# A change to a kernel

A Trainium2 kernel in raw Bass. Each change is traced through the code before it is run; then its result is given, and at the end why.

## The inputs

From the reference program:

~~~python
kernel_name = 'mk_decoder_postln_d2_seqx_r8_5cd9e2'
~~~

The reference program's inputs, by name, type and shape:

~~~text
x: float32 [32, 64, 128]
ctx_1024: float32 [32, 64, 128]
L0_attn_ln1_g: float32 [128]
L0_attn_ln1_b: float32 [128]
L0_attn_ln2_g: float32 [128]
L0_attn_ln2_b: float32 [128]
L0_attn_W1: float32 [128, 512]
L0_attn_b1: float32 [512]
L0_attn_W2: float32 [512, 128]
L0_attn_b2: float32 [128]
L0_xattn_Wq: float32 [128, 128]
L0_xattn_bq: float32 [128]
L0_xattn_Wk: float32 [128, 128]
L0_xattn_bk: float32 [128]
L0_xattn_Wv: float32 [128, 128]
L0_xattn_bv: float32 [128]
L0_xattn_Wo: float32 [128, 128]
L0_xattn_bo: float32 [128]
L0_ffn_wg: float32 [128, 8]
L0_ffn_w1: float32 [8, 128, 512]
L0_ffn_b1: float32 [8, 512]
L0_ffn_w2: float32 [8, 512, 128]
L0_ffn_b2: float32 [8, 128]
L1_attn_W_write: float32 [128, 128]
L1_attn_W_read: float32 [128, 128]
L1_attn_decay: float32 []
L1_attn_log_alpha: float32 []
L1_xattn_w: float32 [128]
L1_xattn_u: float32 [128]
L1_ffn_attention_mask: float32 [4, 1, 512, 512]
L1_ffn_position_ids: int32 [4, 512]
L1_ffn_router_w: float32 [128, 1]
L1_ffn_router_b: float32 [1]
L1_ffn_wq: float32 [128, 128]
L1_ffn_wk: float32 [128, 128]
L1_ffn_wv: float32 [128, 128]
L1_ffn_wo: float32 [128, 128]
L1_ffn_w1: float32 [128, 512]
L1_ffn_w2: float32 [512, 128]
L1_ffn_ln1: float32 [128]
L1_ffn_ln2: float32 [128]
~~~

## The kernel

This version passes the check below. Parts that the changes do not touch are left out, as marked.

~~~python
from contextlib import ExitStack
import numpy as np
import concourse.bass as bass
from concourse import mybir
F32 = mybir.dt.float32
BF16 = mybir.dt.bfloat16
I32 = mybir.dt.int32
U32 = mybir.dt.uint32
ALU = mybir.AluOpType
ACT = mybir.ActivationFunctionType
AX = mybir.AxisListType.X
B, S, D = 32, 64, 128
T = B * S
P = 128
NT = T // P
NQ = NT // 4
H, HD = 16, 8
# ... lines 18 to 23 left out
LN_EPS = 1e-5
RMS_EPS = 1e-6
# ... lines 26 to 29 left out
NS = B // BPS
BT = NT // NS
# ... lines 32 to 74 left out
    at, cols = {}, []
# ... lines 76 to 80 left out
        at[name] = (n, a.shape[1])
# ... lines 82 to 85 left out
def build(nc, io):
    with ExitStack() as ctx:
        def sb(name, shape, dt=F32):
            return ctx.enter_context(nc.sbuf_tensor(name, [P] + shape, dt))
        def sem(name):
            return ctx.enter_context(nc.semaphore(name))
        x_tok = sb("x_tok", [NT, D])
        x_side = sb("x_side", [NT, D])
        work = sb("work", [NT, D])
        xT0 = sb("xT0", [T + 1])
        xT = xT0[:, 1:T + 1]
        ctxT = sb("ctxT", [T])
# ... lines 98 to 102 left out
        probs = sb("probs", [2, H * S])
# ... lines 104 to 111 left out
        mv = sb("mv", [NT, 2])
        var_e = sb("var_e", [NT])
        rstd = sb("rstd", [NT])
        neg_half = sb("neg_half", [NT])
# ... lines 116 to 129 left out
        mb1 = sb("mb1", [E, FC])
        mb2 = sb("mb2", [E, D])
        hT = sb("hT", [2, FC, 512])
        hT_flat = hT[:, :, :, :].rearrange("p a f n -> p (a f n)")
        wcomb = sb("wcomb", [4 * P])
# ... lines 135 to 141 stand in the diff
        fw1 = sb("fw1", [F])
        fw2 = sb("fw2", [FC, D])
        slots_x = sb("slots_x", [2, NS, D])
        slot_x0, slot_x = slots_x[:, 0], slots_x[:, 1]
        wq_own = slots_x[:, :, :, :].rearrange("p a g d -> p (a g) d")
        slot_wp = sb("slot_wp", [5 * NS])
        out_row = sb("out_row", [NS], I32)
        slot_mask = sb("slot_mask", [NS, S])
        slot_s = sb("slot_s", [8])
        slot_angle = sb("slot_angle", [2, NS, 4])
# ... lines 152 to 158 stand in the diff
        room_bf = sb("room_bf", [TOPK * NT, E], BF16)
        rank_row = sb("rank_row", [TOPK * NT], BF16)
        rank_hot = scratch[:, :].bitcast(BF16).rearrange("p (n r) -> p n r", r=P)
        slot_hot = probs[:, 0].bitcast(BF16).rearrange("p (n e c) -> p n e c", e=E, c=2 * CT)
        token_rows = nc.dram_tensor("token_rows", (T, D), F32, kind="Internal").ap()
# ... lines 164 to 168 left out
        def fetched(k, t):
            return x_side[:, t] if k == 0 else k_comp[:, t].rearrange("p g s -> p (g s)")
        with_b2 = routing[:, :].rearrange("p (t d) -> p t d", d=D)
        def route(name, n):
            return routing[:, ROUTE[name]:ROUTE[name] + n]
        sel_pad = mw1[:, 0]
        def sel(t, own=False):
            at = 2 * KEEP * (t % 2) if own else 0
            return sel_pad[:, t * 4 * KEEP + at:t * 4 * KEEP + at + (2 * KEEP if own else 4 * KEEP)]
# ... lines 178 to 203 left out
        def seqs(ap):
            return ap.rearrange("p (b s) -> p b s", s=S)
        def rec_b(q, i):
            return hT[:, q % 2, i]
        def con_at(name):
            a, n = CONST_AT[name]
            return con[:, a:a + n]
        ident = con_at("ident")
# ... lines 212 to 216 left out
        bank = ctx.enter_context(nc.psum_tensor("bank", [P, 8, 512], F32))
# ... lines 218 to 231 left out
        def names(stage, *what):
            return {n: sem(f"{stage}_{n}") for n in what}
        class Chain:
            def __init__(self, eng, s):
                self.eng, self.s, self.n = eng, s, 0
            def mark(self, ins):
                self.n += 1
                ins.then_inc(self.s, 1)
                return self.n
            def wait(self, n):
                self.eng.wait_ge(self.s, n)
            def __call__(self, ins):
                self.wait(self.mark(ins))
# ... lines 245 to 247 left out
        ATT = ("spread", "scores", "shifted", "exp", "transposed", "evacuated", "weighted", "taken", "max", "pad")
        att = {s: names(s, *ATT[:n]) for s, n in (("self", len(ATT) - 2), ("cross", len(ATT)), ("slots", len(ATT) - 2))}
        att["self"]["seeded"], att["cross"]["seeded"] = sem("self_seeded"), sem("cross_seeded")
        LNS = ("stats", "rstd", "y", "yT", "yT_out")
        norm_sems = names("norm", *LNS)
        ln = {s: {**norm_sems, "tiles": NT * i, "quads": NQ * i}
              for i, s in enumerate(("ln1", "ln3", "ln4", "ln5", "ln8"))}
        ln["ln2"] = {**names("norm2", "stats", "rstd"), "tiles": 0, "quads": 0}
        for s in ("ln6", "ln7"):
            ln[s] = {**names(s, *LNS), "tiles": 0, "quads": 0}
        ln["ln1"]["banks"] = ln["ln3"]["banks"] = (7,)
        ln["ln5"]["banks"], ln["ln6"]["banks"], ln["ln7"]["banks"] = (3,), (4,), (5,)
# ... lines 260 to 262 left out
        s_side, s_shift = sem("s_side"), sem("s_shift")
        s_kv, s_q, s_v_free, s_k_free, s_q_free = (sem(n) for n in ("s_kv", "s_q", "s_v_free", "s_k_free", "s_q_free"))
        s_oT, s_oTs, s_wo = sem("s_oT"), sem("s_oTs"), sem("s_wo")
        s_r = names("route", "logits", "chosen", "ranks", "gap", "exp", "slots", "rows", "hot", "found")
        s_moe = names("experts", "zeroed", "stored", "turned", "xT", "out")
# ... lines 268 to 274 stand in the diff
        RG_B = ((0, 0), (0, 1), (1, 0), (1, 1))
        QUERY_BANKS = ((2, 3), (5, 7), (6, 7), (7, 6))
        def rows_of(rg, b):
            at = 64 * rg + 32 * b
            return slice(at, at + 32)
# ... lines 280 to 283 left out
        def att_spread(pool, s, n, before=None, after=None, mult=nc.gpsimd.tensor_tensor, first=0):
            hm = con_at("head_of_row")[:, None, :, None].to_broadcast([P, 2, HG, S])
            for i in range(first, n):
# ... lines 287 to 290 left out
                mult(k_heads[:, i % 2], k_comp[:, i, :, None, :].to_broadcast([P, 2, HG, S]),
# ... lines 292 to 294 left out
        def att_pe(pe, s, n, mask_lhs, mask_of, seed, have_q=None, have_v=None, beside=None, also=None, emptied=None, turned_first=(), later=None, fill=(0, 0, 0)):
# ... lines 296 to 316 left out
            def turn(i):
                pe.wait_ge(s["exp"], i + 1)
# ... lines 319 to 324 left out
            def weigh(i):
# ... lines 326 to 328 left out
                if i >= 2:
                    pe.wait_ge(s["taken"], i - 1)
# ... lines 331 to 358 left out
        def att_act(act, s, n, pad, beside=None, also=None, mask=None):
# ... lines 360 to 364 left out
            for i in range(n):
                if i >= 1:
                    evac(i - 1)
                if pad:
                    act.wait_ge(s["max"], i + 1)
                    if i >= 4:
                        act.wait_ge(s["taken"], i - 3)
                    nc.scalar.activation(pad_exp[:, i % 4], neg_max0[:, i % 4], ACT.Exp).then_inc(s["pad"], 1)
                act.wait_ge(s["shifted"], i + 1)
                nc.scalar.activation(probs[:, i % 2], probs[:, i % 2], ACT.Exp).then_inc(s["exp"], 1)
                if mask and i + 2 < n:
                    nc.scalar.copy(bank[:, 2 * (i % 2) + 1, :].rearrange("p (h k) -> p h k", k=S),
                                   con_at(mask)[:, None, :].to_broadcast([P, 8, S])).then_inc(s["seeded"], 1)
# ... lines 378 to 382 left out
        def att_dve(dve, s, n, pad, link, also=None, beside=None):
            def step(i, j):
# ... lines 385 to 399 left out
                if i is not None:
                    link.wait(have_m)
# ... lines 402 to 407 left out
                if j is not None and pad:
                    link.wait(have_d)
                    have_r = link.mark(nc.vector.reciprocal(r, d))
                if i is not None:
                    link.wait(have_m)
# ... lines 413 to 416 left out
                if j is not None:
                    link.wait(have_r)
                    nc.vector.tensor_tensor(work[:, j].rearrange("p (h d) -> p h d", d=HD), o_view(j)[:, :, 0:HD],
                                            r[:, :, None].to_broadcast([P, H, HD]), ALU.mult).then_inc(s["taken"], 1)
# ... lines 421 to 426 left out
        def ln_stats(s, t):
            def f(link):
                link(nc.vector.bn_stats(stats[:, t], work[:, t]))
                nc.vector.bn_aggr(mv[:, t], stats[:, t]).then_inc(s["stats"], 1)
            return f
        def ln_apply(dve, s, t, out):
            dve.wait_ge(s["rstd"], s["quads"] + t // 4 + 1)
            return nc.vector.tensor_scalar(out, work[:, t], mv[:, t, 0:1], rstd[:, t:t + 1], ALU.subtract, ALU.mult)
        def ln_dve(dve, s, link, head, tail, lag=8):
            summed, told = {}, {}
            for t in range(NT + lag):
                if t < NT:
                    summed[t] = link.mark(head(t))
                if 1 <= t <= NT:
                    link.wait(summed[t - 1])
                    told[t - 1] = link.mark(nc.vector.bn_stats(stats[:, t - 1], work[:, t - 1]))
                if 2 <= t <= NT + 1:
                    link.wait(told[t - 2])
                    nc.vector.bn_aggr(mv[:, t - 2], stats[:, t - 2]).then_inc(s["stats"], 1)
                if t >= lag:
                    tail(t - lag)
        def rstd_of(pool, s, q, link, eps=LN_EPS):
            t = 4 * q
            pool.wait_ge(s["stats"], s["tiles"] + t + 4)
            link(nc.gpsimd.tensor_scalar(var_e[:, t:t + 4], mv[:, t:t + 4, 1], eps, None, ALU.add))
            nc.gpsimd.tensor_tensor(rstd[:, t:t + 4], var_e[:, t:t + 4], neg_half[:, t:t + 4], ALU.pow).then_inc(s["rstd"], 1)
        def ln_pool(pool, s, link, eps=LN_EPS):
            for q in range(NQ):
                rstd_of(pool, s, q, link, eps)
        def keep(bk, n):
            for _ in range(n):
                nc.tensor.matmul(bank[:, bk, :], ident_bf[:, :], mask_bf[:, 0, None, :].to_broadcast([P, 8, S]),
                                 start=True, stop=True)
# ... lines 460 to 488 left out
        def _(sp):
            sp.dma_start(con[:, 0:CON_FIRST], io["const"][:, 0:CON_FIRST]).then_inc(s_con, 16)
            for q in range(NQ):
# ... lines 492 to 494 left out
                if q == 1:
                    sp.dma_start(x_tok[:, :, :], io["x"]).then_inc(s_x, 16)
# ... lines 497 to 500 left out
            sp.dma_start(choice_rows[0:TOPK * T, :].rearrange("(n p) d -> p n d", p=P),
                         hT[:, 0, 0, None, 0:D].to_broadcast([P, TOPK * NT, D])).then_inc(s_moe["zeroed"], 16)
            sp.wait_ge(s_w, 16 * N_W)
            sp.wait_ge(s_x, 16)
            for q in range(NQ):
                sp.wait_ge(ln["ln4"]["y"], ln["ln4"]["tiles"] + 4 * q + 4)
                sp.dma_start(token_rows[q * 512:(q + 1) * 512, :].rearrange("(n p) d -> p n d", p=P),
                             x_tok[:, 4 * q:4 * q + 4]).then_inc(s_moe["stored"], 16)
# ... lines 509 to 515 left out
            for q in range(NQ):
                sp.wait_ge(s_sel["unselected"], q + 1)
                sp.dma_start(io["out"][:, 4 * q:4 * q + 4], x_side[:, 4 * q:4 * q + 4]).then_inc(s_out, 16)
            sp.wait_ge(s_out, 16 * NQ)
            sp.wait_ge(s_sel["placed"], 16 * NS)
            sp.wait_ge(stage_end, 4)
        @block.gpsimd
        def _(pool):
            link = Chain(pool, s_pool)
            tt, ts = nc.gpsimd.tensor_tensor, nc.gpsimd.tensor_scalar
# ... lines 526 to 532 left out
            def norm1(i):
# ... lines 534 to 536 left out
                if 0 <= t < NT:
                    pool.wait_ge(att["self"]["taken"], t + 1)
                    tt(work[:, t], work[:, t], x_tok[:, t], ALU.add).then_inc(s_norm1["summed"], 1)
# ... lines 540 to 545 left out
                if i % 4 == 2 and 0 <= q < NQ:
# ... lines 547 to 549 left out
                    tt(own, own, rows[:, 4:5].to_broadcast([P, 4, D]), ALU.add).then_inc(s_side, 1)
# ... lines 551 to 585 left out
            for e in range(E):
# ... lines 587 to 589 left out
                    if e == E - 1:
                        pool.wait_ge(s_moe["out"], e + j + 1)
                    nc.gpsimd.indirect_dma_start(
                        out=choice_rows[:, :], out_offset=bass.IndirectOffsetOnAxis(ap=place[:, 1, at:at + 1], axis=0),
                        in_=expert_y(e)[:, j], in_offset=None).then_inc(s_moe_st[e % 2], 16)
# ... lines 595 to 636 stand in the diff
                    unselected(w - NQ)
            unselected(NQ - 2)
            unselected(NQ - 1)
            def rms(n):
                pool.wait_ge(s_slot["squares"], n)
                link(ts(slot_s[:, 2:4], slot_s[:, 0:2], 1.0 / D, RMS_EPS, ALU.mult, ALU.add))
                tt(slot_s[:, 4:6], slot_s[:, 2:4], neg_half[:, 0:2], ALU.pow).then_inc(s_slot["rms"], 1)
            rms(1)
            s = ln["ln8"]
            pool.wait_ge(s["stats"], s["tiles"] + NS)
            link(ts(var_e[:, 0:NS], mv[:, 0:NS, 1], LN_EPS, None, ALU.add))
            tt(rstd[:, 0:NS], var_e[:, 0:NS], neg_half[:, 0:NS], ALU.pow).then_inc(s["rstd"], 1)
            pool.wait_ge(s_out, 16 * NQ)
            pool.wait_ge(s_slot["mask"], 1)
            for g in range(NS):
                pool.wait_ge(s["y"], s["tiles"] + g + 1)
                nc.gpsimd.indirect_dma_start(
                    out=io["out"].rearrange("p t d -> (p t) d"),
                    out_offset=bass.IndirectOffsetOnAxis(ap=out_row[:, g:g + 1], axis=0),
                    in_=slot_out[:, g], in_offset=None).then_inc(s_sel["placed"], 16)
            end_stage(pool, 1)
        @block.tensor
        def _(pe):
            mm, tr = nc.tensor.matmul, nc.tensor.transpose
            def cols4(bk, j, n=P):
                return bank[:, bk, j * n:(j + 1) * n]
# ... lines 663 to 682 left out
            pe.wait_ge(att["self"]["taken"], NT)
# ... lines 684 to 733 left out
            def late_queries(i):
# ... lines 735 to 741 left out
                if i in LAST_TILES:
                    pe.wait_ge(att["cross"]["taken"], i - 3)
# ... lines 744 to 763 left out
            def turn_out(q):
                if q >= 2:
                    pe.wait_ge(s_oTs, q - 1)
                pe.wait_ge(att["cross"]["taken"], 4 * q + 4)
# ... lines 768 to 800 left out
            mm(bank[:, 1, E:256], con_at("ones"), oh[:, 0:256 - E], start=True, stop=True).then_inc(s_r["ranks"], 1)
            mm(bank[:, 0, 0:256], con_at("earlier_row"), oh, start=True, stop=True).then_inc(s_r["ranks"], 1)
# ... lines 803 to 808 left out
            tr(bank[:, 3, 0:P], wcomb[:, P:2 * P], ident).then_inc(s_lin["w"], 1)
            pe.wait_ge(s_lin["w_sb"], 1)
            mm(bank[:, 2, 0:P], wcomb[:, 0:P], wcomb[:, 2 * P:3 * P], start=True, stop=True).then_inc(s_lin["w"], 1)
            pe.wait_ge(s_lin["w_sb"], 2)
# ... lines 813 to 819 left out
            def hidden(e):
                pe.wait_ge(s_moe["xT"], e + 1)
                for f in range(FC):
                    if e >= 1:
                        pe.wait_ge(s_mhT, FC * (e - 1) + f + 1)
                    mm(bank[:, f], mw1[:, e, f * P:(f + 1) * P], probs[:, e % 2, 0:512], start=True, stop=True).then_inc(s_mh, 1)
# ... lines 826 to 852 left out
            def weights(q):
                if q >= 1:
                    pe.wait_ge(s_sel["chosen"], 2 * q)
                keep(6, 3)
                pe.wait_ge(ln["ln7"]["yT_out"], q + 1)
                at = COL["router_of"] + KEEP - 1
                for j in range(KEEP):
                    last = mm(row_bank, cols[:, at - j:at - j + KEEP], xT[:, q * 512 + j * S:q * 512 + (j + 1) * S],
                              start=j == 0, stop=j == KEEP - 1)
                last.then_inc(s_sel["weights"], 1)
            def spread_places(q):
                pe.wait_ge(s_sel["chosen"], 2 * q + 1)
                if q >= 1:
                    pe.wait_ge(s_sel["sel"], q)
                mm(told_bank, con_at("ones")[0:KEEP], row_slots(q), start=True, stop=True).then_inc(s_sel["rows"], 1)
            def gather(q):
                pe.wait_ge(s_sel["sel"], q + 1)
                pe.wait_ge(s_sel["rms"], q + 1)
                tiles = range(4 * q, 4 * q + 4)
                g = q // 2
                def slot_rows(t):
                    at = 4 * KEEP * (t // 2 % 4)
                    return slice(at, at + 4 * KEEP)
# ... lines 876 to 882 stand in the diff
                    last = mm(bank[:, 0, at:at + 2 * KEEP], x_tok[:, t], sel(t, True), start=True, stop=True)
                last.then_inc(s_sel["gathered"], 1)
                if q >= 1:
                    pe.wait_ge(s_sel["half_sb"], q)
                else:
                    pe.wait_ge(s_lin["taken"], NQ)
                for first, n in (((0, 1), (1, 1), (2, 2)) if q == 0 else ((0, 4),)):
                    t = 4 * q + first
                    last = mm(bank[:, 2, first * 4 * KEEP:(first + n) * 4 * KEEP], seq_mask[:, min(t, 2)],
                              sel_pad[:, t * 4 * KEEP:(t + n) * 4 * KEEP], start=True, stop=True)
                last.then_inc(s_sel["half"], 1)
                pe.wait_ge(s_sel["chosen"], 2 * q + 2)
                at = FACTS_AT + 2 * KEEP * g
                mm(bank[64 * (q % 2):64 * (q % 2) + 64, 3, at:at + 2 * KEEP], con_at("row_slots")[0:KEEP], row_facts(q),
                   start=True, stop=True).then_inc(s_sel["gathered"], 1)
            def gather_mask(q):
                pe.wait_ge(s_sel["half_sb"], q + 1)
                if q == 0:
                    pe.wait_ge(ln["ln6"]["yT_out"], NQ)
                for t in range(4 * q, 4 * q + 4):
                    g, at = t // BT, 4 * KEEP * (t // 2 % 4)
                    last = mm(bank[at:at + 4 * KEEP, 4, 4 * KEEP * g:4 * KEEP * (g + 1)],
                              half_sb(q)[:, (t % 4) * 4 * KEEP:(t % 4 + 1) * 4 * KEEP], sel(t), start=t % 2 == 0, stop=t % 2 == 1)
                return last
            for w in range(NQ + 3):
# ... lines 908 to 918 stand in the diff
                    keep(0, 2)
                    pe.wait_ge(ln["ln5"]["yT_out"], ln["ln5"]["quads"] + q + 1)
                    for j in range(4):
                        at = (4 * q + j) * P
                        last = mm(cols4(0, j), xT0[:, at:at + P], xT[:, at:at + P], start=True, stop=True)
                    last.then_inc(s_lin["scores"], 1)
                    for j in range(4):
# ... lines 926 to 952 stand in the diff
                if q < NQ:
                    if q >= 1:
                        pe.wait_ge(s_lin["taken"], q)
                    keep(2, 1)
                    pe.wait_ge(s_lin["masked"], q + 1)
                    pe.wait_ge(s_lin["v_sb"], q + 1)
                    for j in range(4):
                        last = mm(cols4(2, j), masked(q)[:, j * P:(j + 1) * P], values_sb(q)[:, j * P:(j + 1) * P],
                                  start=True, stop=True)
                    last.then_inc(s_lin["read"], 1)
                if 1 <= w <= NQ:
                    ln_pe(pe, ln["ln6"], w - 1, x_tok, fill=4)
                if w == NQ:
                    gather(0)
                if 2 <= w <= NQ + 1:
                    ln_pe(pe, ln["ln7"], w - 2, x_tok, fill=4)
            gather(NQ - 1)
            gather_mask(NQ - 2)
            keep(6, 3)
            pe.wait_ge(s_slot["act"], 1)
            for g in range(NS):
                last = mm(bank[:, 6 + g, 0:2 * D], hT_flat[:, 256 + g * P:256 + (g + 1) * P], wqkv[:, 0:2 * D], start=True, stop=True)
# ... lines 975 to 977 left out
            gather_mask(NQ - 1).then_inc(s_sel["gathered"], 1)
# ... lines 979 to 997 left out
            def slot_queries(i):
                pe.wait_ge(s_slot["keys"], 1)
# ... lines 1000 to 1003 left out
            pe.wait_ge(att["slots"]["taken"], NS)
# ... lines 1005 to 1032 left out
        def _(act):
            link = Chain(act, s_act)
            A, cp = nc.scalar.activation, nc.scalar.copy
# ... lines 1036 to 1092 left out
            def turned_out(q):
# ... lines 1094 to 1096 left out
                cp(masked(q), bank[:, q % 2]).then_inc(s_oTs, 1)
# ... lines 1098 to 1103 left out
            A(route("e", NT), route("e", NT), ACT.Exp).then_inc(s_r["exp"], 1)
            link(A(col("t"), col("decay"), ACT.Exp, scale=-1.0))
            A(col("t3"), col("log_alpha"), ACT.Exp).then_inc(s_lin["consts"], 1)
            A(col("ed"), col("w"), ACT.Exp, scale=-1.0)
            A(col("eg"), col("w"), ACT.Exp).then_inc(s_rec["rates"], 1)
            act.wait_ge(s_lin["one_plus"], 1)
            link(A(col("log_gamma"), col("t2"), ACT.Ln))
            link(nc.scalar.mul(col("log_gamma"), col("log_gamma"), -1.0))
            A(decay[:, :], con_at("decay_steps"), ACT.Exp, scale=col("log_gamma")).then_inc(s_lin["consts"], 1)
            act.wait_ge(s_lin["w"], 1)
            cp(wcomb[:, 2 * P:3 * P], bank[:, 3, 0:P]).then_inc(s_lin["w_sb"], 1)
            act.wait_ge(s_lin["w"], 2)
            cp(wcomb[:, 3 * P:4 * P], bank[:, 2, 0:P]).then_inc(s_lin["w_sb"], 1)
            def input_out(e):
# ... lines 1118 to 1120 left out
                cp(probs[:, e % 2, 0:512], bank[:, 6 + e % 2]).then_inc(s_moe["xT"], 1)
# ... lines 1122 to 1130 left out
            def gate(q):
                act.wait_ge(s_quad_in[q], 48)
                for t in range(4 * q, 4 * q + 4):
                    A(fetched(0, t), fetched(0, t), ACT.Copy, scale=route("m0", NT)[:, t:t + 1])
                    last = A(fetched(1, t), fetched(1, t), ACT.Copy, scale=route("m1", NT)[:, t:t + 1])
                last.then_inc(s_lin["gated"], 1)
            def half_out(q):
                act.wait_ge(s_sel["half"], q + 1)
                cp(half_sb(q), bank[:, 2, 0:P]).then_inc(s_sel["half_sb"], 1)
            def norm_act(name, q):
                if (name, q) in SHIFTS:
                    act.wait_ge(s_shift, SHIFTS.index((name, q)) + 1)
                    for t in range(4 * q, 4 * q + 4):
# ... lines 1144 to 1165 stand in the diff
                    k = xT[:, q * 512:(q + 1) * 512]
                    act.wait_ge(ln["ln6"]["yT_out"], q + 1)
                    act.wait_ge(s_rec["ready"], 1)
                    if q >= 2:
                        act.wait_ge(s_rec["sum"], q - 1)
                    A(seqs(rec_b(q, 2))[:, :, 2:S], seqs(k)[:, :, 1:S - 1], ACT.Exp, scale=-1.0).then_inc(s_rec["scan"], 1)
                    A(rec_b(q, 0), k, ACT.Exp).then_inc(s_rec["exp_k"], 1)
                    A(rec_b(q, 3), k, ACT.Exp, bias=col("u")).then_inc(s_rec["exp"], 1)
# ... lines 1174 to 1177 left out
                if w >= 2:
                    norm_act("ln7", w - 2)
                    ln_act(act, ln["ln7"], w - 2)
            act.wait_ge(s_sel["gathered"], 2 * NQ - 1)
            cp(hT_flat[:, 256:512], bank[:, 0, 0:NS * P]).then_inc(s_slot["act"], 1)
# ... lines 1183 to 1196 left out
            cp(k_comp[:, 0:NS].rearrange("p t g n -> p (t g n)"), bank[:, 7, 4 * S:]).then_inc(s_slot["keys"], 1)
            att_act(act, att["slots"], NS, False)
            act.wait_ge(s_slot["pe"], 4)
            cp(hT_flat[:, 0:256], bank[:, 7, 0:256]).then_inc(s_slot["act"], 1)
            act.wait_ge(s_slot["pe"], 6)
            cp(hT_flat[:, 256:512], bank[:, 0, 0:256]).then_inc(s_slot["act"], 1)
# ... lines 1203 to 1206 left out
        def _(dve):
            link = Chain(dve, s_dve)
            tt, ts, stt, cp = nc.vector.tensor_tensor, nc.vector.tensor_scalar, nc.vector.scalar_tensor_tensor, nc.vector.tensor_copy
            dve.wait_ge(s_con, 16)
            cp(ident_bf[:, :], ident).then_inc(s_setup, 1)
            a = CONST_AT["band"][0]
            cp(mask_bf[:, :, :].rearrange("p a n -> p (a n)"), con[:, a:a + 2 * S]).then_inc(s_setup, 1)
            s1, told = ln["ln1"], {}
            def norm1(i):
# ... lines 1216 to 1220 left out
                if 0 <= t < NT:
                    link.wait(told[t])
                    nc.vector.bn_aggr(mv[:, t], stats[:, t]).then_inc(s1["stats"], 1)
                q = (i - 12) // 4
                if i % 4 == 0 and 0 <= q < NQ:
                    r = slice(4 * q, 4 * q + 4)
                    dve.wait_ge(s1["rstd"], q + 1)
                    stt(var_e[:, r], mv[:, r, 0], -1.0, rstd[:, r], ALU.mult, ALU.mult).then_inc(s_norm1["shift"], 1)
# ... lines 1229 to 1237 left out
            def told_quad(s, q, summed):
                tiles = range(4 * q, 4 * q + 4)
                n = []
                for t in tiles:
                    link.wait(summed[t % 4])
                    n.append(link.mark(nc.vector.bn_stats(stats[:, t], work[:, t])))
                for t in tiles:
                    link.wait(n[t % 4])
                    nc.vector.bn_aggr(mv[:, t], stats[:, t]).then_inc(s["stats"], 1)
# ... lines 1247 to 1254 left out
            def second_norm(q, centred):
                tiles = range(4 * q, 4 * q + 4)
                dve.wait_ge(ln["ln2"]["rstd"], q + 1)
                n = []
                for t in tiles:
                    link.wait(centred[t % 4])
                    n.append(link.mark(stt(work[:, t], work[:, t], rstd[:, t:t + 1], x_tok[:, t], ALU.mult, ALU.add)))
                told_quad(ln["ln3"], q, n)
            def third_norm(q):
                if q == 0:
                    dve.wait_ge(s1["y"], NT)
                for t in range(4 * q, 4 * q + 4):
                    ln_apply(dve, ln["ln3"], t, x_tok[:, t]).then_inc(ln["ln3"]["y"], 1)
# ... lines 1268 to 1295 left out
            for q in range(1, NQ + 1):
                if q < NQ:
                    projected(q)
                for t in range(4 * q - 4, 4 * q):
                    ln_apply(dve, ln["ln4"], t, x_tok[:, t]).then_inc(ln["ln4"]["y"], 1)
# ... lines 1301 to 1322 left out
            tt(route("e", NT), route("m1", NT), route("m0", NT), ALU.subtract).then_inc(s_r["gap"], 1)
            dve.wait_ge(s_r["exp"], 1)
# ... lines 1325 to 1347 left out
            link(nc.vector.tensor_reduce(route("at", n), by_tile(2), AX, ALU.add))
# ... lines 1349 to 1354 left out
            for c in range(n // 8):
# ... lines 1356 to 1358 left out
                tt(rank_hot[:, r], row_index_bf[:, None, :].to_broadcast([P, 8, P]),
                   rank_row[:, r, None].to_broadcast([P, 8, P]), ALU.is_equal).then_inc(s_r["hot"], 1)
            link(nc.vector.tensor_reduce(valid, v_ok, AX, ALU.add))
            link(tt(route("m0", n), route("m0", n), valid, ALU.mult))
            found = bank[:, 4, 0:E * 2 * CT].rearrange("p (s c) -> p s c", c=2)
            a, late, own = route("tot", E * CT), route("run", E * CT), route("at", E * CT)
            dve.wait_ge(s_r["found"], 1)
            link(ts(a, found[:, :, 1], float(P), float(-P), ALU.mult, ALU.add))
            link(tt(a, a, found[:, :, 0], ALU.add))
            link(ts(late, a, float(T), float(-T), ALU.is_ge, ALU.mult))
            link(stt(own, a, 0.0, con_at("spare"), ALU.is_lt, ALU.mult))
            link(tt(late, late, a, ALU.add))
            link(ts(place[:, 0], late, 0.0, None, ALU.max))
            tt(place[:, 1], own, a, ALU.add).then_inc(s_r["slots"], 1)
            dve.wait_ge(s_lin["consts"], 1)
            link(ts(col("half_alpha"), col("t3"), 0.5, None, ALU.mult))
            ts(col("t2"), col("t"), 1.0, None, ALU.add).then_inc(s_lin["one_plus"], 1)
            dve.wait_ge(s_lin["consts"], 2)
            link(tt(decay[:, :], decay[:, :], con_at("causal"), ALU.mult))
            dve.wait_ge(s_rec["rates"], 1)
            ed, eg = probsT[:, 0, 512:1024], probsT[:, 1, 512:1024]
            ts(ed, con_at("carry"), col("ed"), None, ALU.mult)
            ts(eg, con_at("carry"), col("eg"), None, ALU.mult)
# ... lines 1382 to 1389 stand in the diff
            for e in range(E):
                dve.wait_ge(s_mo, e + 1)
                if e >= 2:
                    dve.wait_ge(s_moe_st[e % 2], 16 * CT * (e // 2))
                if e == E - 1:
# ... lines 1395 to 1398 left out
                tt(expert_y(e), bank[:, 4 + e % 2].rearrange("p (t d) -> p t d", d=D),
                   mb2[:, e:e + 1].to_broadcast([P, 4, D]), ALU.add).then_inc(s_moe["out"], 1)
            nc.vector.memset(sel_pad, 0.0)
            for j in (0, 1):
                for i in (1, 2):
                    last = nc.vector.memset(seqs(rec_b(j, i))[:, :, 0:2], 0.0)
            last.then_inc(s_rec["ready"], 1)
            def quad(ap, q):
                return ap[:, 4 * q:4 * q + 4]
            def told(s, q, n=None):
                if n:
                    link.wait(n)
                marks = [link.mark(nc.vector.bn_stats(stats[:, t], work[:, t])) for t in range(4 * q, 4 * q + 4)]
                for t in range(4 * q, 4 * q + 4):
                    link.wait(marks[t % 4])
                    nc.vector.bn_aggr(mv[:, t], stats[:, t]).then_inc(s["stats"], 1)
            def shift(s, q):
                r = slice(4 * q, 4 * q + 4)
                dve.wait_ge(s["rstd"], s["quads"] + q + 1)
                stt(var_e[:, r], mv[:, r, 0], -1.0, rstd[:, r], ALU.mult, ALU.mult).then_inc(s_shift, 1)
            def norm(name, q):
                s = ln[name]
                if (name, q) in SHIFTS:
                    return shift(s, q)
                if name == "ln7":
                    dve.wait_ge(s["y"], 4 * q)
                for t in range(4 * q, 4 * q + 4):
# ... lines 1426 to 1440 stand in the diff
                dve.wait_ge(s_lin["scores"], q + 1)
                if q >= 2:
                    dve.wait_ge(s_lin["read"], q - 1)
                tt(masked(q).rearrange("p (t n) -> p t n", n=P), bank[:, 0].rearrange("p (t n) -> p t n", n=P),
                   decay[:, None, :].to_broadcast([P, 4, P]), ALU.mult).then_inc(s_lin["masked"], 1)
            def add_reads(q):
                dve.wait_ge(s_lin["read"], q + 1)
                stt(quad(work, q), bank[:, 2].rearrange("p (t n) -> p t n", n=P), col("half_alpha"), quad(x_tok, q),
                    ALU.mult, ALU.add).then_inc(s_lin["taken"], 1)
                dve.wait_ge(s_lin["taken"], q + 1)
                told(ln["ln6"], q)
            def recurrence(q):
                a, bb = probs[:, q % 2, 0:512], probs[:, q % 2, 512:1024]
                c = ctxT[:, q * 512:(q + 1) * 512]
# ... lines 1455 to 1466 stand in the diff
                split = lambda a: a.rearrange("p (j k) -> p j k", k=KEEP)
                dve.wait_ge(s_sel["weights"], q + 1)
                link(ts(row_weights(q), row_bank, col("router_b")[0:KEEP], None, ALU.add))
                link(nc.vector.max(row_best(q), row_weights(q)))
                link(nc.vector.max_index(row_at(q), row_best(q), row_weights(q)))
                tt(split(row_slots(q)), spread3(row_at(q)), split(con_at("row_slots")[0:KEEP]), ALU.mult).then_inc(s_sel["chosen"], 1)
                ts(row_facts(q)[:, KEEP:], row_best(q), row_best(q)[:, KEEP - 1:KEEP], None, ALU.is_gt).then_inc(s_sel["chosen"], 1)
            def select(q):
                dve.wait_ge(s_sel["rows"], q + 1)
                at = 16 * KEEP * q
                tt(sel_pad[:, at:at + 16 * KEEP].rearrange("p (t f c) -> p t f c", f=4, c=2 * KEEP)[:, :, 0::3, :],
                   told_bank.rearrange("p (t f c) -> p t f c", f=2, c=2 * KEEP),
                   con_at("own_pos")[:, None, None, :].to_broadcast([P, 2, 2, 2 * KEEP]), ALU.is_equal).then_inc(s_sel["sel"], 1)
            experts_sum(0)
# ... lines 1481 to 1505 stand in the diff
                    norm("ln7", w - 2)
            dve.wait_ge(s_sel["gathered"], 2 * NQ - 1)
            link(cp(slot_wp[:, 0:3 * NS], bank[:, 1, 0:3 * NS]))
            def squares_of(src):
                for g in range(NS):
                    last = stt(scrap(g + 4 * (src is slot_x)), src[:, g], 1.0, src[:, g], ALU.mult, ALU.mult,
                               accum_out=slot_s[:, g:g + 1])
                last.then_inc(s_slot["squares"], 1)
            def scaled(src, n):
                dve.wait_ge(s_slot["rms"], n)
                for g in range(NS):
                    last = ts(hT_flat[:, g * P:(g + 1) * P], src[:, g], slot_s[:, 4 + g:5 + g], None, ALU.mult)
                last.then_inc(s_slot["hn"], 1)
            ang, k = slot_angle[:, 0], slot_angle[:, 1]
            for g in range(NS):
                link(ts(ang[:, g], con_at("inv_freq"), slot_wp[:, 3 * g + 1:3 * g + 2], None, ALU.mult))
            link(ts(k, ang, float(1 / (2 * np.pi)), 12582912.0, ALU.mult, ALU.add))
            link(ts(k, k, -12582912.0, None, ALU.add))
            link(stt(ang, k, -6.28125, ang, ALU.mult, ALU.add))
            link(stt(ang, k, float(-(2 * np.pi - 6.28125)), ang, ALU.mult, ALU.add))
            link(ts(ang, ang, 3.1415925, -3.1415925, ALU.min, ALU.max))
            link(stt(k, ang, -1.0, ang, ALU.mult, ALU.max))
            ts(k, k, -1.0, float(np.pi / 2), ALU.mult, ALU.add).then_inc(s_slot["angle"], 1)
# ... lines 1529 to 1531 left out
            dve.wait_ge(s_sel["gathered"], 2 * NQ + 1)
# ... lines 1533 to 1565 left out
            dve.wait_ge(s_slot["keys"], 1)
# ... lines 1567 to 1576 left out
            link.wait(kept[-1])
            m = [link.mark(stt(work[:, g], slot_x[:, g], weight(g), slot_x0[:, g], ALU.mult, ALU.add)) for g in range(NS)]
            s = ln["ln8"]
            for g in range(NS):
                link.wait(m[g])
                m[g] = link.mark(nc.vector.bn_stats(stats[:, g], work[:, g]))
            for g in range(NS):
                link.wait(m[g])
                nc.vector.bn_aggr(mv[:, g], stats[:, g]).then_inc(s["stats"], 1)
            dve.wait_ge(s["rstd"], s["quads"] + 1)
            for g in range(NS):
                ts(slot_out[:, g], work[:, g], mv[:, g, 0:1], rstd[:, g:g + 1], ALU.subtract, ALU.mult).then_inc(s["y"], 1)
# ... lines 1589 to 1654 left out
~~~

## The check

Each version is built for the chip and then run in the instruction-level simulator with its race detector on. The run must end, and the outputs must be finite and agree with the reference within bounds. A version can fail by a data race, a semaphore race, a deadlock, NaN or inf, wrong values, a read of memory that it has not written, or a refusal by the build. The simulator fills memory that was never written with NaN and refuses most reads of bytes that still belong to an earlier tile. The race detector takes semaphore waits and drains, with what follows from them, as order. Queue order serves between TensorE's matmuls and transposes, except in the row-tile case below; on another engine it does not order a compute instruction's write after an earlier compute instruction's read, whatever the distance. It also counts as data races, when nothing orders them, two engines on one PSUM bank and 32-partition quadrant, reads included; two matmuls from different row tiles of one tiling mode into one bank and quadrant; and two Pool instructions in which different Q7 cores both read or both write the same 16 partitions, the cores being counted from each operand's start partition. A wait on an engine's compute instruction covers its earlier compute instructions. Most reads of SBUF or PSUM bytes last written under another tensor's name are refused, padding included.

## Change 1, to the kernel above

~~~diff
--- before.py
+++ after.py
@@ -135,7 +135,7 @@
         decay = sb("decay", [P])
         seq_mask = sb("seq_mask", [3, P])
         pos_i = sb("pos_i", [NT], I32)
-        w_pos = sb("w_pos", [3, NT])
+        w_pos = sb("w_pos", [4, NT])
         fqkv = sb("fqkv", [3 * D])
         wqkv = sb("wqkv", [3 * D])
         fwo = sb("fwo", [D])
@@ -152,7 +152,7 @@
         slot_trig = sb("slot_trig", [2, NS, 4])
         routing = sb("routing", [2048])
         ROUTE = {"onehot": 0, "logits": 256, "eq": 384, "gate": 512, "tot": 640, "run": 896, "at": 1152, "m0": 1408,
-                 "m1": 1424, "c": 1440, "e": 1456, "square": 1472, "plus": 1488, "twice": 1504}
+                 "m1": 1424, "c": 1440, "e": 1456, "square": 1472, "twice": 1488, "plus": 1504}
         place = sb("place", [2, E * CT], I32)
         inside = sb("inside", [3, TOPK * NT * CT])
         told_bf = sb("told_bf", [TOPK * NT, CT, 2], BF16)
@@ -268,7 +268,7 @@
         s_moe_in = [sem(f"moe_in{e}") for e in range(E)]
         s_moe_st = [sem(f"moe_placed{i}") for i in (0, 1)]
         s_lin = names("lin", "w", "w_sb", "consts", "one_plus", "scores", "masked", "v", "v_sb", "read", "taken", "gated", "added")
-        s_rec = names("rec", "ready", "rates", "exp", "ekv", "mult", "sum", "tok", "taken", "scan", "exp_k")
+        s_rec = names("rec", "ready", "rates", "exp", "mult", "sum", "tok", "taken", "scan", "exp_k")
         s_sel = names("sel", "rms", "weights", "chosen", "rows", "sel", "half", "half_sb", "gathered", "unselected", "placed")
         s_slot = names("slot", "squares", "rms", "hn", "pe", "act", "angle", "trig", "rope", "keys", "values", "mask", "written", "seeded")
         block = ctx.enter_context(nc.Block())
@@ -595,42 +595,36 @@
                 if e + AHEAD < E:
                     fetch(e + AHEAD)
             def add_first(q):
-                pool.wait_ge(s_lin["gated"], q)
+                pool.wait_ge(s_lin["gated"], q - 1)
                 side = x_side[:, 4 * q:4 * q + 4]
                 tt(side, side, x_tok[:, 4 * q:4 * q + 4], ALU.add).then_inc(s_lin["added"], 1)
             def rms_of_all(q):
                 r = slice(4 * q, 4 * q + 4)
                 square, plus, twice = (route(n, NT)[:, r] for n in ("square", "plus", "twice"))
-                link(tt(square, mv[:, r, 1], rstd[:, r], ALU.mult))
-                link(tt(square, square, rstd[:, r], ALU.mult))
-                link(ts(plus, square, RMS_EPS, None, ALU.add))
-                tt(w_pos[:, 0, r], plus, neg_half[:, r], ALU.pow).then_inc(s_sel["rms"], 1)
-                link(ts(twice, square, LN_EPS / 4, None, ALU.add))
-                link(tt(twice, twice, neg_half[:, r], ALU.pow))
+                link(tt(square, rstd[:, r], rstd[:, r], ALU.mult))
+                link.mark(ts(plus, square, -LN_EPS, 1 + RMS_EPS, ALU.mult, ALU.add))
+                link(ts(twice, square, -LN_EPS, 1 + LN_EPS / 4, ALU.mult, ALU.add))
+                both = routing[:, ROUTE["twice"]:ROUTE["twice"] + 2 * NT].rearrange("p (a n) -> p a n", n=NT)
+                tt(w_pos[:, 0:2, r], both[:, :, r], neg_half[:, None, r].to_broadcast([P, 2, 4]), ALU.pow).then_inc(s_sel["rms"], 1)
             def unselected(q):
                 pool.wait_ge(ln["ln7"]["y"], 4 * q + 4)
+                pool.wait_ge(s_sel["rms"], q + 1)
                 for t in range(4 * q, 4 * q + 4):
-                    last = ts(x_side[:, t], x_tok[:, t], route("twice", NT)[:, t:t + 1], None, ALU.mult)
+                    last = ts(x_side[:, t], x_tok[:, t], w_pos[:, 0, t:t + 1], None, ALU.mult)
                 last.then_inc(s_sel["unselected"], 1)
             rstd_of(pool, ln["ln5"], 0, link)
-            add_first(1)
             for w in range(NQ + 2):
+                if w == 1:
+                    rstd_of(pool, ln["ln6"], 0, link, LN_EPS / 4)
                 if w + 1 < NQ:
                     rstd_of(pool, ln["ln5"], w + 1, link)
-                if w + 2 < NQ:
+                if w < 2:
                     add_first(w + 2)
                 q = w - 1
-                if 0 <= q < NQ:
+                if 1 <= q < NQ:
                     rstd_of(pool, ln["ln6"], q, link, LN_EPS / 4)
                 if w >= 2:
                     rstd_of(pool, ln["ln7"], w - 2, link)
-                if 0 <= q < NQ:
-                    if q >= 2:
-                        pool.wait_ge(s_rec["sum"], q - 1)
-                    pool.wait_ge(s_rec["exp_k"], q + 1)
-                    tt(seqs(rec_b(q, 1))[:, :, 2:S], seqs(rec_b(q, 0))[:, :, 1:S - 1],
-                       seqs(ctxT[:, q * 512:(q + 1) * 512])[:, :, 1:S - 1], ALU.mult).then_inc(s_rec["ekv"], 1)
-                if w >= 2:
                     pool.wait_ge(ln["ln7"]["rstd"], w - 1)
                     rms_of_all(w - 2)
                 if w >= NQ:
@@ -876,7 +870,7 @@
                 if q >= NQ - 2:
                     pe.wait_ge(s_rec["taken"], NQ)
                     for t in range(0 if q == NQ - 2 else 4 * q, 4 * q + 4):
-                        mm(bank[slot_rows(t), 1, 3 * (t // BT):3 * (t // BT) + 3], sel(t), w_pos[:, :, t],
+                        mm(bank[slot_rows(t), 1, 3 * (t // BT):3 * (t // BT) + 3], sel(t), w_pos[:, 1:4, t],
                            start=t % 2 == 0, stop=t % 2 == 1)
                 for t in tiles:
                     at = 2 * KEEP * t
@@ -908,11 +902,34 @@
                 q = w - 3
                 if q >= 0:
                     weights(q)
+                q = w - 2
+                if 0 <= q < NQ:
+                    if q == 3:
+                        gather_mask(0)
+                        gather(1)
+                    if q >= 1:
+                        pe.wait_ge(s_rec["taken"], q)
+                    mm(bank[:, 5], ident, x_tok[:, 4 * q:4 * q + 4].rearrange("p t d -> p (t d)"), start=True, stop=True)
+                    keep(0, 2 if q < 3 else 0)
+                    pe.wait_ge(s_rec["mult"], q + 1)
+                    for j in range(4):
+                        at = 512 + j * P
+                        mm(cols4(5, j), probs[:, q % 2, at:at + P], ident, start=False, stop=True, skip_group_check=True)
                 q = w
                 if q < NQ:
                     ln_pe(pe, ln["ln5"], q, x_tok, fill=10 if q == 0 else 3)
-                    if q >= 3:
-                        pe.wait_ge(s_rec["taken"], q - 2)
+                q = w - 2
+                if 0 <= q < NQ:
+                    pe.wait_ge(s_rec["sum"], q + 1)
+                    for j in range(4):
+                        last = mm(cols4(5, j), probs[:, q % 2, j * P:(j + 1) * P], ident, start=False, stop=True, skip_group_check=True)
+                    last.then_inc(s_rec["tok"], 1)
+                    if q == 3:
+                        spread_places(2)
+                        gather(2)
+                        gather_mask(1)
+                q = w
+                if q < NQ:
                     if q >= 1:
                         pe.wait_ge(s_lin["masked"], q)
                         pe.wait_ge(s_lin["v_sb"], q)
@@ -926,27 +943,6 @@
                         at = (4 * q + j) * P
                         last = mm(cols4(1, j), xT[:, at:at + P], wcomb[:, 3 * P:4 * P], start=True, stop=True)
                     last.then_inc(s_lin["v"], 1)
-                q = w - 2
-                if 0 <= q < NQ:
-                    if q == 3:
-                        gather_mask(0)
-                        gather(1)
-                    pe.wait_ge(s_lin["v_sb"], min(w + 1, NQ))
-                    if q >= 1:
-                        pe.wait_ge(s_rec["taken"], q)
-                    mm(bank[:, 1], ident, x_tok[:, 4 * q:4 * q + 4].rearrange("p t d -> p (t d)"), start=True, stop=True)
-                    pe.wait_ge(s_rec["mult"], q + 1)
-                    for j in range(4):
-                        at = 512 + j * P
-                        mm(cols4(1, j), probs[:, q % 2, at:at + P], ident, start=False, stop=True, skip_group_check=True)
-                    pe.wait_ge(s_rec["sum"], q + 1)
-                    for j in range(4):
-                        last = mm(cols4(1, j), probs[:, q % 2, j * P:(j + 1) * P], ident, start=False, stop=True, skip_group_check=True)
-                    last.then_inc(s_rec["tok"], 1)
-                    if q == 3:
-                        spread_places(2)
-                        gather(2)
-                        gather_mask(1)
                 if w >= 3 and w != 5:
                     spread_places(w - 3)
                 q = w
@@ -1144,22 +1140,23 @@
                         A(x_tok[:, t], work[:, t], ACT.Identity, bias=var_e[:, t:t + 1], scale=rstd[:, t:t + 1])\
                             .then_inc(ln[name]["y"], 1)
             act.wait_ge(s_r["slots"], 1)
-            gate(1)
             for w in range(NQ + 2):
-                if w + 2 < NQ:
-                    gate(w + 2)
                 q = w
                 if q < NQ:
                     norm_act("ln5", q)
                     ln_act(act, ln["ln5"], q)
+                q = w - 2
+                if q >= 0:
+                    act.wait_ge(s_rec["tok"], q + 1)
+                    cp(work[:, 4 * q:4 * q + 4].rearrange("p t d -> p (t d)"), bank[:, 5]).then_inc(s_rec["taken"], 1)
+                q = w
+                if q < NQ:
                     act.wait_ge(s_lin["v"], q + 1)
                     if q >= 2:
                         act.wait_ge(s_lin["read"], q - 1)
                     cp(values_sb(q), bank[:, 1]).then_inc(s_lin["v_sb"], 1)
-                q = w - 2
-                if q >= 0:
-                    act.wait_ge(s_rec["tok"], q + 1)
-                    cp(work[:, 4 * q:4 * q + 4].rearrange("p t d -> p (t d)"), bank[:, 1]).then_inc(s_rec["taken"], 1)
+                if w < 2:
+                    gate(w + 2)
                 q = w - 1
                 if 0 <= q < NQ:
                     ln_act(act, ln["ln6"], q)
@@ -1382,8 +1379,8 @@
             ts(wqkv[:, 0:D], fqkv[:, 0:D], col("ln1"), HD ** -0.5, ALU.mult, ALU.mult)
             ts(wqkv[:, D:3 * D], fqkv[:, D:3 * D], col("ln1"), None, ALU.mult)
             ts(fw1[:, :], fw1[:, :], col("ln2"), None, ALU.mult)
-            link(cp(w_pos[:, 1], pos_i[:, :]))
-            link(cp(w_pos[:, 2], con_at("out_row")))
+            link(cp(w_pos[:, 2], pos_i[:, :]))
+            link(cp(w_pos[:, 3], con_at("out_row")))
             at = COL["router_of"]
             link(nc.vector.memset(cols[:, at:at + 2 * KEEP - 1], 0.0))
             link(cp(cols[:, at + KEEP - 1:at + KEEP], col("router")))
@@ -1426,15 +1423,15 @@
                     ln_apply(dve, s, t, x_tok[:, t]).then_inc(s["y"], 1)
             def experts_sum(q):
                 dve.wait_ge(s_quad_in[q], 48)
-                if q >= 1:
-                    dve.wait_ge(s_lin["added"], q)
-                    dve.wait_ge(s_lin["gated"], q)
-                if q == 0:
+                if q < 2:
+                    r = range(4 * q, 4 * q + 4)
                     m = [link.mark(stt(work[:, t], fetched(0, t), route("m0", NT)[:, t:t + 1], x_tok[:, t], ALU.mult, ALU.add))
-                         for t in range(4)]
-                    m = [(link.wait(m[t]), link.mark(stt(work[:, t], fetched(1, t), route("m1", NT)[:, t:t + 1], work[:, t],
-                                                         ALU.mult, ALU.add)))[1] for t in range(4)]
+                         for t in r]
+                    m = [(link.wait(m[t % 4]), link.mark(stt(work[:, t], fetched(1, t), route("m1", NT)[:, t:t + 1], work[:, t],
+                                                             ALU.mult, ALU.add)))[1] for t in r]
                     return told(ln["ln5"], q, m[-1])
+                dve.wait_ge(s_lin["added"], q - 1)
+                dve.wait_ge(s_lin["gated"], q - 1)
                 told(ln["ln5"], q, link.mark(tt(quad(work, q), quad(x_side, q), quad(k_comp, q).rearrange("p t g s -> p t (g s)"),
                                                 ALU.add)))
             def mask_scores(q):
@@ -1455,12 +1452,15 @@
                 if q >= 2:
                     dve.wait_ge(s_rec["tok"], q - 1)
                 dve.wait_ge(s_rec["scan"], q + 1)
-                link(nc.vector.tensor_tensor_scan(bb, eg, rec_b(q, 2), 0.0, ALU.mult, ALU.add))
+                n = link.mark(nc.vector.tensor_tensor_scan(bb, eg, rec_b(q, 2), 0.0, ALU.mult, ALU.add))
+                dve.wait_ge(s_rec["exp_k"], q + 1)
+                keys = link.mark(tt(seqs(rec_b(q, 1))[:, :, 2:S], seqs(rec_b(q, 0))[:, :, 1:S - 1], seqs(c)[:, :, 1:S - 1], ALU.mult))
+                link.wait(n)
                 link(tt(bb, bb, c, ALU.mult))
                 link(tt(bb, bb, con_at("steps"), ALU.add))
                 dve.wait_ge(s_rec["exp"], q + 1)
                 tt(bb, bb, rec_b(q, 3), ALU.mult).then_inc(s_rec["mult"], 1)
-                dve.wait_ge(s_rec["ekv"], q + 1)
+                link.wait(keys)
                 nc.vector.tensor_tensor_scan(a, ed, rec_b(q, 1), 0.0, ALU.mult, ALU.add).then_inc(s_rec["sum"], 1)
             spread3 = lambda a: a[:, None, :].to_broadcast([KEEP, KEEP, KEEP])
             def choose(q):
@@ -1481,25 +1481,27 @@
             for w in range(NQ + 3):
                 if w == NQ + 2:
                     nc.vector.memset(hT_flat[:, 3072:4096], 0.0)
-                if w == 0:
-                    norm("ln5", 0)
+                if w < 2:
+                    norm("ln5", w)
+                if w == 1:
+                    add_reads(0)
                 if w + 1 < NQ:
                     experts_sum(w + 1)
-                if 1 <= w < NQ:
+                if 2 <= w < NQ:
                     norm("ln5", w)
                 if 2 <= w < NQ + 2:
                     recurrence(w - 2)
                 if w >= 3:
                     choose(w - 3)
-                if 1 <= w <= NQ:
+                if 2 <= w <= NQ:
                     add_reads(w - 1)
+                if 2 <= w < NQ + 2:
+                    dve.wait_ge(s_rec["taken"], w - 1)
+                    told(ln["ln7"], w - 2)
                 if w < NQ:
                     mask_scores(w)
                 if 1 <= w <= NQ:
                     norm("ln6", w - 1)
-                if 2 <= w < NQ + 2:
-                    dve.wait_ge(s_rec["taken"], w - 1)
-                    told(ln["ln7"], w - 2)
                 if w >= 3:
                     select(w - 3)
                 if 2 <= w < NQ + 2:
~~~

### Trace

1. Hunks in order.
 - `w_pos` grows from 3 to 4 rows; `plus` and `twice` swap places in `ROUTE` (1504, 1488); semaphore `ekv` goes.
 - Pool: `add_first` only for quads 2 and 3; new arithmetic in `rms_of_all`; `unselected` scales by `w_pos[:, 0]`; the key product is removed; `rstd_of(ln6, 0)` moves up.
 - PE: `gather` reads `w_pos[:, 1:4, t]`; the recurrence output moves from bank 1 to bank 5 and is split around `ln_pe(ln5)`; `keep(0, ...)` is added.
 - ACT: `gate` only for quads 2 and 3; the `taken` copy comes from bank 5, ahead of the `v_sb` copy.
 - DVE: position rows shift to 2 and 3; `experts_sum(1)` takes the fused form; `recurrence` makes the key product; `add_reads(0)` and `told(ln7)` move up.

2. Values of `rms_of_all`. With r = rstd, r² = 1/(var + LN_EPS), so var·r² = 1 − LN_EPS·r². `plus` is that plus RMS_EPS and `twice` is that plus LN_EPS/4, matching the old formulas; `rstd_of(ln7)` uses the default LN_EPS. `both` starts at 1488 and spans 32 columns: row 0 is `twice`, row 1 is `plus`. Hence `w_pos[:, 0]` is the `unselected` scale and `w_pos[:, 1:4]` is plus, position, out row, the old order for `slot_wp`. The pow operands are all [P, 2, 4] in SBUF, legal for Pool.

3. Ordering in `rms_of_all`. `link.mark(plus)` adds 1 without a wait; `link(twice)` waits for the next count, which covers both. The pow then reads completed bytes. `unselected(q)` waits `s_sel["rms"]` q+1 before reading `w_pos[:, 0]`. `gather(2)` reads tiles 0 to 11 after rms 3, and `gather(3)` reads tiles 12 to 15 after rms 4. Every byte has its writer.

4. Quads through the experts sum. Gate(2) and gate(3) raise `gated` to 1 and 2; `add_first(2)` waits 1, `add_first(3)` waits 2; `experts_sum(2)` waits `added` 1 and `experts_sum(3)` waits 2. The counts agree. For q=1, `m` is indexed by `t % 4`, the second product waits each first product, and `told` waits the last mark. Its x_tok read is of ln4 output, ordered by SP waiting `ln4` y, the stores, the expert fetches and `s_mo`; the fetch lines themselves are left out, and quad 0 rests on the same chain.

5. Does bank 5 collide with ln7, whose `banks` is `(5,)`? At w=2, q=0 there has been no ln7 quad; the earlier users are the experts' outputs, `bank[:, 4 + e % 2]` among them, read by DVE before ln5 statistics, which gate PE's ln5 transposes. At w=3, q=1, `weights(0)` runs first and waits ln7 `yT_out` 1, so ACT has finished quad 0. At w=5, `weights(2)` waits 3, covering quad 2. In the other direction, ln7 transposes of quad q need its y, which follows DVE's `told(ln7)`, behind `s_rec["taken"]`.

6. Could the `fill=4` of `ln_pe(ln7)` write bank 5 while ACT still makes the `taken` copy? The body of `ln_pe` is left out, so its bank is not shown. For w=2 and 3 PE has already waited `v_sb` w+1, which ACT posts after `taken`. For w=4, `ln_pe(ln6, 3)` needs ln6 y, and DVE makes it after waiting `taken` 3. For w=5, `gather(2)` waits `taken` 4. Even a fill in bank 5 is ordered.

7. Accumulation across the split. `mm(bank[:, 5], ident, ...)` has `start=True`; the next eight per quad have `start=False`. Between them go `keep(0, ...)`, bank 0, and the ln5 transposes, bank 3. By the PSUM page of the Trainium skill, `first_mm` clears only the bank containing its output, so bank 5 keeps its bits and sums.

8. `keep(0, 2)` against readers of bank 0. At w=2, mask_scores(1) was the last reader, and PE waited `masked` 2 before read(1) at w=1. At w=4 it waited `masked` 4 at w=3. `gather(0)` fills bank 0 at the end of w=4; at w=5 the count is zero, so gathered columns survive. This closes.

9. Bank 1. The removed wait `v_sb` min(w+1, NQ) protected ACT's copy of the v values from the recurrence output there. The v matmuls still wait `v_sb` q. `gather(2)` in bank 1 comes after read(3), which waited `v_sb` 4. Nothing is lost with that block.

10. `recurrence` on DVE. `keys` reads `rec_b(q, 0)` after `exp_k` q+1. The writer of `ctxT` is not printed; the removed Pool product read it behind this same wait, and the DVE product with `c` already ran behind the earlier `scan` wait. The zeroed columns 0:2 of `rec_b(q, 1)` come from DVE memsets; ACT waits `ready` before posting `scan`, so they are ordered. For q=2 the overwrite of `rec_b(0, 1)` follows `wait_ge(tok, 1)`, and tok(0) followed PE's wait on `sum` 1, hence the old scan read. ACT overwrites `rec_b(q, 0)` for q=2 after `sum` 1, later on DVE than keys(0). The scan `a` waits `keys`, and the first product with `bb` waits `n`. The views are [P, 8, 62] on all sides.

11. Deadlock walk, w=0 and 1. DVE: norm ln5 0, experts_sum(1), mask_scores(0). ACT posts v_sb 1, then gate(2); Pool adds quad 2. At w=1 DVE runs norm ln5 1 (Pool made that rstd at w=0), then add_reads(0), whose read 1 PE posted at w=0. Pool's early `rstd_of(ln6, 0)` needs exactly those statistics, and experts_sum(2) needs `added` 1, already given.

12. w=2. DVE: experts_sum(3) with `added` 2 from Pool at w=1, norm ln5 2, recurrence(0) from ACT's w=1 exponentials, add_reads(1), then the wait for `taken` 1. PE: bank-5 identity, mult 1, ln5 2 transposes, sum 1, tok 1. ACT evacuates ln5 2, then takes tok 1, then waits v 3. PE's v needs ln5 `yT_out` 3, `masked` 2 and `v_sb` 2. DVE resumes with told(ln7, 0), then mask_scores(2). Pool: ln5 3, ln6 1, ln7 0, all fed in DVE's order. No cycle.

13. w=5. PE: weights(2), gather_mask(0), gather(1), identity, mult 4, sum 4, tok 4, spread_places(2), gather(2). ACT gives `taken` 4 and DVE then passes told(ln7, 3) and reaches select(2), whose `rows` 3 comes from spread_places(2), whose `chosen` 5 came from choose(2) before the `taken` wait. ACT's `half_out` calls are not printed; the gathers keep their place relative to tok. No cycle shows.

14. Reuse of `work`, `mv`, `var_e`, `stats`. ACT's copy to `work[q]` follows tok, which follows PE's ln6 transposes and so DVE's read of `work[q]`. told(ln7, q) overwrites `mv[q]` after `taken`, later than the ln6 use. The order of `norm` calls per w, ln5 then ln6 then ln7, is unchanged, so `SHIFTS.index` still matches.

15. Weighing. No fault was found. The riskiest new access is the recurrence output in ln7's bank 5; it closes with `pe.wait_ge(ln["ln7"]["yT_out"], q + 1)` in `weights` on one side and the `taken` wait before `told(ln["ln7"], w - 2)` on the other. Residual risk lies in unprinted bodies such as `ln_pe`, `row_bank` and `told_bank`. The forecast is a pass.

Verdict before the run: it passes the check (chance of passing: 87 in 100).

### Result

The version passed the check.

## Why change 1 passed

A near version produced NaN or inf:

~~~text
NonfiniteError: bank has 18064 nan elements, 13.78173828125%
~~~

From that version to this one:

~~~diff
--- before.py
+++ after.py
@@ -911,5 +911,5 @@
                         pe.wait_ge(s_rec["taken"], q)
                     mm(bank[:, 5], ident, x_tok[:, 4 * q:4 * q + 4].rearrange("p t d -> p (t d)"), start=True, stop=True)
-                    keep(0, 2)
+                    keep(0, 2 if q < 3 else 0)
                     pe.wait_ge(s_rec["mult"], q + 1)
                     for j in range(4):
~~~

The easiest place to break is bank 0 at `w` = 5. `gather(0)` has written it at the end of `w` = 4, and in the recurrence block `gather(1)` writes it again just before the added `keep`. These columns are `at = 2 * KEEP * t`. No printed line copies them until `cp(hT_flat[:, 256:512], bank[:, 0, 0:NS * P])`, after `wait_ge(s_sel["gathered"], 2 * NQ - 1)`.

Each `keep(0, ...)` matmul writes all 512 columns with `start=True`, so a call there replaces the gathered rows of quads 0 and 1. No race is raised, because TensorE queue order holds. `keep(0, 2 if q < 3 else 0)` gives zero matmuls at `q` = 3. At `q` = 0, 1 and 2 the call precedes `gather(0)`, and `pe.wait_ge(s_lin["masked"], q + 1)` in the previous trip's read, with that trip's own `q`, has already ordered DVE's bank-0 reads.

The near version called `keep(0, 2)` at `q` = 3 too, the only differing line, and ended with `NonfiniteError: bank has 18064 nan elements`. Likely the `mask_bf` values put in place of gathered rows overflowed in the slot stage; the values of `band` and the path to the NaNs are not printed. The deciding rule, a matmul with `start=True` overwriting its output, is on the PSUM skill page as `first_mm`; the line order is in the code.

The trace in hindsight. The forecast was right. Step 8 decided it: "at w=5 the count is zero, so gathered columns survive" is exactly the line the near version lacked. Step 15 ranked bank 5 as the riskiest access instead, though the near run broke bank 0.

The recounted waits agree: `masked` 2 before `w` = 2 and 4 before `w` = 4; `rows` 3 and `chosen` 5 in step 13; `rms` 3 and 4 in step 3.

Steps 4, 6, 7, 10 and 13 lean partly on left-out lines: the fetches, the bank of the `ln_pe` fills, the writer of `ctxT`, the `half_out` calls. The pass settles these for the simulator only; the chip was not run.

To carry over. When filler matmuls that write a whole PSUM bank are added inside a software-pipelined loop, check for every trip, above all the last, whether that bank already holds results that are copied out only later; the row-tile case apart, TensorE queue order raises no race for such an overwrite where the copy-out waits for a TensorE matmul behind the fillers.
